# A change to a kernel

A Trainium2 kernel in Tile. Each change is traced through the code before it is run; then its result is given, and at the end why.

## The inputs

From the reference program:

~~~python
kernel_name = 'mk_seq_preln_d1_jaxref_r8_1b1e2f'
_drawn_inputs = setup_inputs
def setup_inputs(seed: int=0):
    np.random.seed(seed)
    _w = jnp.asarray
    def _L0_attn_setup():
        import jax, jax.numpy as jnp
        import numpy as np
        B, T, D = (2, 256, 128)
        H = 16
        HD = D // H
        key = jax.random.key(seed)
        ks = jax.random.split(key, 6)
        s = D ** (-0.5)
        x = jax.random.normal(ks[0], (B, T, D), dtype=jnp.float32)
        Wq = jax.random.normal(ks[1], (D, D), dtype=jnp.float32) * s
        Wk = jax.random.normal(ks[2], (D, D), dtype=jnp.float32) * s
        Wv = jax.random.normal(ks[3], (D, D), dtype=jnp.float32) * s
        Wo = jax.random.normal(ks[4], (D, D), dtype=jnp.float32) * s
        bo = jnp.zeros((D,), dtype=jnp.float32)
        return {'x': x, 'Wq': Wq, 'Wk': Wk, 'Wv': Wv, 'Wo': Wo, 'bo': bo}
    _L0_attn_in = _L0_attn_setup()
    def _L0_ffn_setup():
        import jax, jax.numpy as jnp
        import numpy as np
        TEMPERATURE = 1.0
        TOPK = 2
        key = jax.random.key(seed)
        ks = jax.random.split(key, 6)
        S, B, H, F, E = (256, 4, 128, 512, 8)
        x = jax.random.normal(ks[0], (S, B, H), dtype=jnp.float32)
        gate_w = jax.random.normal(ks[1], (E, H), dtype=jnp.float32) * (1.0 / np.sqrt(H))
        w1 = jax.random.normal(ks[2], (E, H, F), dtype=jnp.float32) * (1.0 / np.sqrt(H))
        b1 = jnp.zeros((E, F), dtype=jnp.float32)
        w2 = jax.random.normal(ks[3], (E, F, H), dtype=jnp.float32) * (1.0 / np.sqrt(F))
        b2 = jnp.zeros((E, H), dtype=jnp.float32)
        return {'x': x, 'gate_w': gate_w, 'w1': w1, 'b1': b1, 'w2': w2, 'b2': b2}
    _L0_ffn_in = _L0_ffn_setup()
    _d = {'L0_attn_x': _L0_attn_in['x'], 'L0_attn_Wq': _L0_attn_in['Wq'], 'L0_attn_Wk': _L0_attn_in['Wk'], 'L0_attn_Wv': _L0_attn_in['Wv'], 'L0_attn_Wo': _L0_attn_in['Wo'], 'L0_attn_bo': _L0_attn_in['bo'], 'L0_ffn_gate_w': _L0_ffn_in['gate_w'], 'L0_ffn_w1': _L0_ffn_in['w1'], 'L0_ffn_b1': _L0_ffn_in['b1'], 'L0_ffn_w2': _L0_ffn_in['w2'], 'L0_ffn_b2': _L0_ffn_in['b2']}
    _x0 = _d['L0_attn_x']
    _d['L0_attn_x'] = jax.random.normal(jax.random.fold_in(jax.random.key(seed), 1), (8, 512, 128), dtype=_x0.dtype)
    del _x0
    return _d
def setup_inputs(seed=0):
    import zlib
    import numpy as np
    out = dict(_drawn_inputs(seed))
    spreads = {'L0_attn_bo': (0.0, 0.1), 'L0_ffn_b1': (0.0, 0.274), 'L0_ffn_b2': (0.0, 0.1)}
    factors = {}
    for name, (base, spread) in spreads.items():
        noise = np.random.default_rng([zlib.crc32(name.encode()), seed]).standard_normal(out[name].shape)
        drawn = base * np.exp(spread * noise) if base else spread * noise
        out[name] = jnp.asarray(drawn.astype(out[name].dtype))
    for name, factor in factors.items():
        out[name] = (out[name] * factor).astype(out[name].dtype)
    return out
~~~

## The kernel

This version passes the check below.

~~~python
from contextlib import ExitStack
import concourse.bass as bass
import concourse.tile as tile
from concourse import mybir
from concourse.bass import ts
from concourse.masks import make_identity, make_causal_mask
from concourse._compat import with_exitstack
F32 = mybir.dt.float32
F32R = mybir.dt.float32r
I32 = mybir.dt.int32
BF16 = mybir.dt.bfloat16
AF = mybir.ActivationFunctionType
ALU = mybir.AluOpType
AX = mybir.AxisListType
PSUM = bass.MemoryType.PSUM
DRAM = bass.MemoryType.DRAM
P = 128
EPS = 1e-5
NEG = -1e30
HIGH = -4096
@with_exitstack
def preln_attn_moe(ctx: ExitStack, tc: tile.TileContext, x, wq, wk, wv, wo, bo,
                   gate_w, w1, b1, w2, b2, out):
    nc = tc.nc
    B, T, D = x.shape
    E, _, F = w1.shape
    H, HD = 16, 8
    NT = T // P
    G, HG = 4, 4
    NP = H // 2
    FC = F // P
    SCALE = HD ** -0.5
    KS, KT = 62, 64
    LEAD = 0.65
    S_UNITS = (((3, 0),), ((0, 0), (2, P)), ((1, 0),))
    T_UNITS = (((0, 0),), ((1, 0), (3, 3 * P)), ((2, 0),))
    GROUPS = ((0, 1, 2, 3), (4, 5, 6), (7,))
    def tiles_of(n):
        return (2 * n * T + E * (P - 1)) // P
    MAXT = max(tiles_of(len(g)) for g in GROUPS)
    WB1, WB2 = 2 * F, 2 * F + FC
    WROW = WB2 + D
    const = ctx.enter_context(tc.tile_pool(name="const", bufs=1))
    work = ctx.enter_context(tc.tile_pool(name="work", bufs=2))
    small = ctx.enter_context(tc.tile_pool(name="small", bufs=2))
    dram = ctx.enter_context(tc.tile_pool(name="dram", bufs=2, space=DRAM))
    slots = ctx.enter_context(tc.tile_pool(name="slots", bufs=1, space=DRAM))
    ps_sc = ctx.enter_context(tc.tile_pool(name="ps_sc", bufs=2, space=PSUM))
    ps_mm = ctx.enter_context(tc.tile_pool(name="ps_mm", bufs=2, space=PSUM))
    ps_o = ctx.enter_context(tc.tile_pool(name="ps_o", bufs=1, space=PSUM))
    ps_y = ctx.enter_context(tc.tile_pool(name="ps_y", bufs=1, space=PSUM))
    def load_x(b):
        t = work.tile([P, NT, D], F32, tag="x", name=f"x_{b}", bufs=3)
        nc.sync.dma_start(out=t, in_=x[b].rearrange("(c p) d -> p c d", p=P))
        return t
    xt = {0: load_x(0)}
    def load_w(w, name):
        t = const.tile([P, D], F32, tag=name, name=name)
        nc.sync.dma_start(out=t, in_=w)
        return t
    wq_sb, wk_sb = load_w(wq, "wq_sb"), load_w(wk, "wk_sb")
    wv_sb, wo_sb = load_w(wv, "wv_sb"), load_w(wo, "wo_sb")
    bo_sb = const.tile([P, D], F32, tag="bo", name="bo_sb")
    nc.sync.dma_start(out=bo_sb, in_=bo.partition_broadcast(P))
    ident = const.tile([P, P], F32, tag="ident", name="ident")
    make_identity(nc, ident)
    ident_bf = const.tile([P, P], BF16, tag="identbf", name="ident_bf")
    nc.vector.tensor_copy(ident_bf, ident)
    mask = const.tile([P, P], F32, tag="mask", name="mask")
    make_causal_mask(nc, mask, mask_val=NEG)
    mask_bf = const.tile([P, 2, P], BF16, tag="maskbf", name="mask_bf")
    for k in range(2):
        nc.vector.tensor_copy(mask_bf[:, k, :], mask)
    mhalf = const.tile([P, NT], F32, tag="mhalf", name="mhalf")
    nc.gpsimd.memset(mhalf, -0.5)
    ones = const.tile([P, 32], F32, tag="ones", name="ones")
    nc.vector.memset(ones, 1.0)
    rev = const.tile([P, NT, E], F32, tag="rev", name="rev")
    q2_buf, k2_buf, va_buf = [], [], []
    def packed_buffers(k):
        q2 = const.tile([P, NP, T], F32R, tag=f"q2{k}", name=f"q2{k}")
        k2 = const.tile([P, NP, T], F32R, tag=f"k2{k}", name=f"k2{k}")
        nc.vector.memset(q2.bitcast(F32), 0.0)
        nc.gpsimd.memset(k2.bitcast(F32), 0.0)
        for u in range(2):
            nc.scalar.dma_start(
                out=k2[64 * u + KS : 64 * u + KT].bitcast(F32).rearrange(
                    "p n t -> p (n t)"
                ).rearrange("p (a r) -> p a r", r=32),
                in_=ones[0:2].unsqueeze(1).to_broadcast([2, NP * T // 32, 32]),
            )
        q2_buf.append(q2)
        k2_buf.append(k2)
        va = const.tile([P, NT, H, 32], F32, tag=f"va{k}", name=f"va{k}")
        nc.gpsimd.memset(va, 0.0)
        nc.gpsimd.memset(va[:, :, :, HD : HD + 1], 1.0)
        va_buf.append(va)
    packed_buffers(0)
    def mm_tile(name):
        return ps_mm.tile([P, T], F32, tag="mm", name=name)
    lower_bf = const.tile([P, P], BF16, tag="lowerbf", name="lower_bf")
    ones_bf = const.tile([P, P], BF16, tag="onesbf", name="ones_bf")
    number = const.tile([1, MAXT, E], F32, tag="number", name="number")
    zero = const.tile([P, D], F32, tag="zero", name="zero")
    gwT = const.tile([P, E], F32, tag="gwT", name="gwT")
    b1T = const.tile([P, E, FC], F32, tag="b1T", name="b1T")
    wrows = slots.tile([E, P, WROW], F32, tag="wrows", name="wrows")
    xs, ys = [], []
    for k, g in enumerate(GROUPS):
        n = tiles_of(len(g))
        xs.append(slots.tile([n * P, D], F32, tag=f"xs{k}", name=f"xs{k}"))
        ys.append(slots.tile([n * P, D], F32, tag=f"ys{k}", name=f"ys{k}"))
    def setup():
        yield -0.62
        packed_buffers(1)
        yield -0.5
        nc.gpsimd.memset(lower_bf, 1.0)
        nc.gpsimd.affine_select(
            out=lower_bf, in_=lower_bf, pattern=[[1, P]], compare_op=ALU.is_gt,
            fill=0.0, base=0, channel_multiplier=-1,
        )
        nc.gpsimd.memset(ones_bf, 1.0)
        nc.gpsimd.iota(
            number, pattern=[[1, MAXT], [0, E]], base=0, channel_multiplier=0,
            allow_small_or_imprecise_dtypes=True,
        )
        nc.gpsimd.memset(zero, 0.0)
        for e in range(E):
            nc.gpsimd.memset(rev[:, :, e : e + 1], float(E - e))
        gw_raw = const.tile([E, D], F32, tag="gwraw", name="gw_raw")
        nc.sync.dma_start(out=gw_raw, in_=gate_w)
        b1_raw = const.tile([E * FC, P], F32, tag="b1raw", name="b1_raw")
        nc.sync.dma_start(out=b1_raw, in_=b1.rearrange("e (c f) -> (e c) f", f=P))
        yield 0.4
        for dst, src, n in ((gwT, gw_raw, E), (b1T, b1_raw, E * FC)):
            pt = mm_tile(f"setup_{dst.name}")
            nc.tensor.transpose(pt[:, :n], src, ident[:n, :n])
            nc.vector.tensor_copy(
                dst if n == E else dst.rearrange("p e c -> p (e c)"), pt[:, :n]
            )
        yield 0.5
        nc.sync.dma_start(
            out=wrows[:, :, WB1:WB2].rearrange("e p c -> p e c"), in_=b1T
        )
        nc.sync.dma_start(
            out=wrows[:, :, WB2:].rearrange("e p h -> p e h"),
            in_=b2.partition_broadcast(P),
        )
        for e in range(E):
            yield 0.6 + 0.3 * e
            nc.sync.dma_start(out=wrows[e, :, 0:F], in_=w1[e])
            nc.sync.dma_start(
                out=wrows[e, :, F : 2 * F].rearrange("p (c h) -> p c h", c=FC),
                in_=w2[e].rearrange("(c p) h -> p c h", p=P),
            )
        for k in range(len(GROUPS)):
            yield 3.1 + 0.3 * k
            nc.sync.dma_start(
                out=xs[k].rearrange("(c p) d -> p c d", p=P),
                in_=zero.unsqueeze(1).to_broadcast([P, xs[k].shape[0] // P, D]),
            )
    def layernorm_T(src, name, t):
        stats = small.tile([P, NT, 6], F32, tag="stats", name=f"stats_{name}")
        mv = small.tile([P, NT, 2], F32, tag="mv", name=f"mv_{name}")
        for c in range(NT):
            nc.vector.bn_stats(stats[:, c, :], src[:, c, :])
            nc.vector.bn_aggr(mv[:, c, :], stats[:, c, :])
        rstd = small.tile([P, NT], F32, tag="rstd", name=f"rstd_{name}")
        ve = small.tile([P, NT], F32, tag="ve", name=f"ve_{name}")
        nc.vector.tensor_scalar(ve, mv[:, :, 1], EPS, None, ALU.add)
        nc.gpsimd.tensor_tensor(rstd, ve, mhalf, ALU.pow)
        yield t[0]
        xn = work.tile(
            [P, NT, D], F32, tag=f"xn{name[0]}", name=f"xn_{name}",
            bufs=1 if name[0] == "a" else 5,
        )
        for c in range(NT):
            nc.vector.tensor_scalar(
                xn[:, c, :], src[:, c, :], mv[:, c, 0:1], rstd[:, c : c + 1],
                ALU.subtract, ALU.mult,
            )
        yield t[1]
        pt = mm_tile(f"xnTp_{name}")
        for c in range(NT):
            nc.tensor.transpose(pt[:, ts(c, P)], xn[:, c, :], ident)
        xnT = work.tile([P, T], F32, tag=f"xnT{name[0]}", name=f"xnT_{name}", bufs=1)
        nc.scalar.copy(xnT, pt)
        return xn, xnT
    packed, shifted, attended, added = set(), set(), set(), set()
    def project():
        for b in range(B):
            yield b - 1.8
            if b > 0:
                xt[b] = load_x(b)
            yield b - 1.30
            _, xnT = yield from layernorm_T(xt[b], f"a{b}", (b - 1.27, b - 1.23))
            yield b - 1.20
            half = work.tile([P, 4, T], F32, tag="half", name=f"half_{b}", bufs=1)
            halves = dram.tile([4, P, T], F32, tag="halves", name=f"halves_{b}")
            for s, w in enumerate((wq_sb, wk_sb)):
                pq = mm_tile(f"pq_{b}_{s}")
                nc.tensor.matmul(pq, lhsT=w, rhs=xnT, start=True, stop=True)
                hi, lo = half[:, 2 * s, :], half[:, 2 * s + 1, :]
                nc.vector.tensor_scalar(
                    hi.bitcast(I32), pq.bitcast(I32), HIGH, None, ALU.bitwise_and
                )
                nc.vector.tensor_tensor(lo, pq, hi, ALU.subtract)
                yield b - 1.16 + 0.06 * s
                nc.sync.dma_start(
                    out=halves[2 * s : 2 * s + 2].rearrange("s p t -> p s t"),
                    in_=half[:, 2 * s : 2 * s + 2, :],
                )
            nc.gpsimd.tensor_tensor(
                xt[b], xt[b], bo_sb.unsqueeze(1).to_broadcast([P, NT, D]), ALU.add
            )
            assert b < 2 or (b - 2, G - 1, 2) in shifted
            yield b - 0.99
            assert b < 2 or (b - 2, G - 1) in attended
            for s, (dst, order) in enumerate(
                ((q2_buf[b % 2], (0, 0, 1, 1)), (k2_buf[b % 2], (0, 1, 0, 1)))
            ):
                for c, l in enumerate(order):
                    nc.sync.dma_start(
                        out=dst[c::8].bitcast(F32),
                        in_=halves[2 * s + l].rearrange("(n r) t -> r n t", n=NP),
                    )
            packed.add(b)
            yield b - 0.85
            assert b < 2 or b - 2 in added
            pv = mm_tile(f"pv_{b}")
            for c in range(NT):
                nc.tensor.matmul(
                    pv[:, ts(c, P)], lhsT=xnT[:, ts(c, P)], rhs=wv_sb, start=True,
                    stop=True,
                )
            nc.scalar.copy(
                va_buf[b % 2].rearrange("p c h r -> p (c h) r")[:, :, 0:HD],
                pv.rearrange("p (n d) -> p n d", d=HD),
            )
    def shifts():
        late = []
        def transposed(b, g, nh):
            pt = mm_tile(f"nmTp_{b}_{g}")
            nc.tensor.transpose(
                pt[:32, :P], nh.rearrange("p u n t l -> p (u n t l)"), ident
            )
            nmT = small.tile([32, P], F32, tag="nmT", name=f"nmT_{b}_{g}")
            nc.scalar.copy(nmT, pt[:32, :P])
            late.append(lambda: rows(b, g, nmT))
        def rows(b, g, nmT):
            for u in range(2):
                for l in range(2):
                    r = 64 * u + KS + l
                    nc.sync.dma_start(
                        out=q2_buf[b % 2][r : r + 1, 2 * g : 2 * g + 2].bitcast(F32),
                        in_=nmT[16 * u + l : 16 * u + 16 : 2],
                    )
            shifted.add((b, g, 2))
        for b in range(B):
            for g in range(G):
                t0 = b - LEAD + g / G
                yield t0
                assert b in packed
                q2, k2 = q2_buf[b % 2], k2_buf[b % 2]
                nm = small.tile([P, 2, 2, NT], F32, tag="nm", name=f"nm_{b}_{g}")
                for pr in range(2):
                    n = 2 * g + pr
                    for i, unit in enumerate(S_UNITS):
                        yield t0 + (3 * pr + i) / 24
                        ps = ps_sc.tile([P, 2, T], F32, tag="sc", name=f"s_{b}_{n}_{i}")
                        for u in range(2):
                            r = slice(64 * u, 64 * u + KS)
                            for t, at in unit:
                                W = (t + 1) * P
                                nc.tensor.matmul(
                                    ps[:, u, at : at + W], lhsT=q2[r, n, ts(t, P)],
                                    rhs=k2[r, n, :W], start=(at == 0), stop=False,
                                    skip_group_check=True,
                                )
                        m = len(unit)
                        for u in range(2):
                            if m == 1:
                                t, _ = unit[0]
                                dst = ps[:, u, ts(t, P)]
                            else:
                                dst = ps[:, u, :].rearrange(
                                    "p (a q) -> p a q", q=P
                                )[:, 0:4:3, :]
                            nc.tensor.matmul(
                                dst, lhsT=ident_bf,
                                rhs=mask_bf if m == 2 else mask_bf[:, 0, :],
                                start=False, stop=True, skip_group_check=True,
                            )
                        for t, at in unit:
                            nc.vector.tensor_reduce(
                                nm[:, :, pr, t],
                                ps[:, :, at : at + (t + 1) * P],
                                AX.X, ALU.max, negate=True,
                            )
                        if late:
                            late.pop(0)()
                nh = small.tile([P, 2, 2, NT, 2], F32, tag="nh", name=f"nh_{b}_{g}")
                nc.vector.tensor_scalar(
                    nh[:, :, :, :, 0].bitcast(I32), nm.bitcast(I32), HIGH, None,
                    ALU.bitwise_and,
                )
                nc.vector.tensor_tensor(
                    nh[:, :, :, :, 1], nm, nh[:, :, :, :, 0], ALU.subtract
                )
                late.append(lambda b=b, g=g, nh=nh: transposed(b, g, nh))
        while late:
            late.pop(0)()
            yield B - LEAD + 0.05
    x1, x1d = {}, {}
    def attend():
        products, late, on, po_of = [], [], {}, {}
        def go_on():
            ready = late[:1]
            del late[:1]
            if products:
                products.pop(0)()
            for step in ready:
                step()
        def product(b, g, pts, unit, first, last):
            va = va_buf[b % 2]
            if first:
                po_of[b, g] = ps_o.tile([P, T], F32, tag="po", name=f"po_{b}_{g}")
            po = po_of[b, g]
            for j, at in unit:
                for pr in range(2):
                    for u in range(2):
                        h = 2 * pr + u
                        nc.tensor.matmul(
                            po[32 * h : 32 * h + 32, j * P :],
                            lhsT=va[:, j, HG * g + h, :],
                            rhs=pts[pr][:, u, at : at + T - j * P],
                            start=(first and j == 0), stop=(last and j == 2),
                        )
            if last:
                ob = work.tile([P, T], F32, tag="ob", name=f"ob_{b}_{g}", bufs=1)
                nc.scalar.copy(ob, po)
                late.append(lambda: divide(b, ob, g))
                if g == G - 1:
                    added.add(b)
        def divide(b, ob, g):
            if g == 0:
                on[b] = work.tile([P, NT, D], F32, tag="on", name=f"on_{b}", bufs=1)
            pt = mm_tile(f"oqp_{b}_{g}")
            for t in range(NT):
                nc.tensor.transpose(pt[:, ts(t, P)], ob[:, ts(t, P)], ident)
            oq = pt.rearrange("p (k r) -> p k r", r=32)
            rd = small.tile([P, NT * HG], F32, tag="rd", name=f"rd_{b}_{g}")
            nc.vector.reciprocal(rd, oq[:, :, HD])
            nc.vector.tensor_tensor(
                on[b].rearrange("p t (g h d) -> p t g h d", g=G, h=HG)[:, :, g],
                pt.rearrange("p (t h r) -> p t h r", t=NT, h=HG)[:, :, :, 0:HD],
                rd.rearrange("p (t h) -> p t h", t=NT).unsqueeze(3).to_broadcast(
                    [P, NT, HG, HD]
                ),
                ALU.mult,
            )
            if g == G - 1:
                late.append(lambda: out_T(b))
        def out_T(b):
            pt = mm_tile(f"oTp_{b}")
            for t in range(NT):
                nc.tensor.transpose(pt[:, ts(t, P)], on[b][:, t, :], ident)
            oT = work.tile([P, T], F32, tag="oT", name=f"oT_{b}", bufs=1)
            nc.scalar.copy(oT, pt)
            late.append(lambda: out_project(b, oT))
        def out_project(b, oT):
            pp = mm_tile(f"pp_{b}")
            for t in range(NT):
                nc.tensor.matmul(
                    pp[:, ts(t, P)], lhsT=oT[:, ts(t, P)], rhs=wo_sb, start=True,
                    stop=True,
                )
            x1[b] = work.tile([P, NT, D], F32, tag="x1", name=f"x1_{b}")
            nc.vector.tensor_tensor(
                x1[b], pp.rearrange("p (c d) -> p c d", c=NT), xt[b], ALU.add
            )
        for b in range(B):
            for g in range(G):
                yield b + g / G
                assert (b, g, 2) in shifted
                q2, k2 = q2_buf[b % 2], k2_buf[b % 2]
                for i, unit in enumerate(T_UNITS):
                    pts = []
                    for pr in range(2):
                        yield b + g / G + (2 * i + pr + 0.5) / 24
                        n = 2 * g + pr
                        ps = ps_sc.tile([P, 2, T], F32, tag="sc", name=f"st_{b}_{n}_{i}")
                        for u in range(2):
                            r = slice(64 * u, 64 * u + KT)
                            for j, at in unit:
                                nc.tensor.matmul(
                                    ps[:, u, at : at + T - j * P],
                                    lhsT=k2[r, n, ts(j, P)], rhs=q2[r, n, j * P :],
                                    start=(at == 0), stop=True, skip_group_check=True,
                                )
                        W = sum(T - j * P for j, _ in unit)
                        pt = work.tile(
                            [P, 2, T], F32, tag="pt", name=f"pt_{b}_{n}_{i}", bufs=4
                        )
                        nc.scalar.activation(
                            pt[:, :, :W], ps[:, :, :W], AF.Exp, scale=SCALE
                        )
                        for j, at in unit:
                            d = pt[:, :, at : at + P]
                            nc.gpsimd.affine_select(
                                out=d, in_=d, pattern=[[0, 2], [1, P]],
                                compare_op=ALU.is_ge, fill=0.0, base=0,
                                channel_multiplier=-1,
                            )
                        pts.append(pt)
                        go_on()
                    products.append(lambda b=b, g=g, pts=pts, unit=unit, i=i: product(
                        b, g, pts, unit, i == 0, i == 2))
                attended.add((b, g))
        t = B
        while products or late:
            t += 0.5 / 24
            yield t
            go_on()
    gate = const.tile([P, B, 2, NT], F32, tag="gate", name="gate")
    pick = const.tile([P, B, 2, NT * E], F32, tag="pick", name="pick")
    rank = const.tile([P, B, NT * E], F32, tag="rank", name="rank")
    xn2, carry, slot, owner, scatters = {}, {}, {}, {}, {}
    V = nc.vector
    def route():
        for b in range(B):
            group = next(g for g in GROUPS if b in g)
            now = [b + 1.26]
            def soon():
                now[0] += 0.035
                return now[0]
            yield now[0]
            x1d[b] = dram.tile([P, NT, D], F32, tag="x1d", name=f"x1d_{b}", bufs=B)
            nc.sync.dma_start(out=x1d[b], in_=x1[b])
            xn2[b], x2T = yield from layernorm_T(x1[b], f"f{b}", (soon(), soon()))
            yield soon()
            pl = mm_tile(f"pl_{b}")
            for c in range(NT):
                nc.tensor.matmul(
                    pl[:, c * E : (c + 1) * E], lhsT=x2T[:, ts(c, P)], rhs=gwT,
                    start=True, stop=True,
                )
            def t8(tag, dtype=F32):
                return small.tile([P, NT, E], dtype, tag=tag, name=f"{tag}_{b}", bufs=1)
            def t1(tag):
                return small.tile([P, NT], F32, tag=tag, name=f"{tag}_{b}", bufs=1)
            def wide(a):
                return a.unsqueeze(2).to_broadcast([P, NT, E])
            lg = pl[:, : NT * E].rearrange("p (c e) -> p c e", e=E)
            mx = t1("mx")
            V.tensor_reduce(mx, lg, AX.X, ALU.max)
            ls = t8("ls")
            V.tensor_tensor(ls, lg, wide(mx), ALU.subtract)
            ex = t8("ex")
            nc.scalar.activation(ex, ls, AF.Exp)
            yield soon()
            sm = t1("sm")
            V.tensor_reduce(sm, ex, AX.X, ALU.add)
            rs = t1("rs")
            V.reciprocal(rs, sm)
            pb = t8("pb")
            V.tensor_tensor(pb, ex, wide(rs), ALU.mult)
            left = pb
            for k in range(2):
                m = gate[:, b, k, :]
                V.tensor_reduce(m, left, AX.X, ALU.max)
                eq = t8(f"eq{k}")
                V.tensor_tensor(eq, left, wide(m), ALU.is_equal)
                V.tensor_tensor(eq, eq, rev, ALU.mult)
                km = t1(f"km{k}")
                V.tensor_reduce(km, eq, AX.X, ALU.max)
                f = pick[:, b, k, :].rearrange("p (c e) -> p c e", e=E)
                V.tensor_tensor(f, eq, wide(km), ALU.is_equal)
                if k == 0:
                    left = t8("left")
                    V.scalar_tensor_tensor(left, f, -2.0, pb, ALU.mult, ALU.add)
                yield soon()
            sel = t8("sel", BF16)
            V.tensor_tensor(
                sel.rearrange("p c e -> p (c e)"), pick[:, b, 0, :], pick[:, b, 1, :],
                ALU.add,
            )
            before = small.tile([P, NT + 1, E], BF16, tag="before", name=f"before_{b}")
            if b == group[0]:
                V.memset(before[:, 0, :], 0.0)
            else:
                V.tensor_copy(before[:, 0, :], carry[b - 1])
            for c in range(NT):
                V.tensor_tensor(
                    before[:, c + 1, :], before[:, c, :], sel[:, c, :], ALU.add
                )
            carry[b] = before[:, NT, :]
            yield soon()
            pr = mm_tile(f"pr_{b}")
            nc.tensor.matmul(
                pr[:, : NT * E], lhsT=lower_bf, rhs=sel.rearrange("p c e -> p (c e)"),
                start=True, stop=False,
            )
            nc.tensor.matmul(
                pr[:, : NT * E], lhsT=ones_bf,
                rhs=before[:, 0:NT, :].rearrange("p c e -> p (c e)"), start=False,
                stop=True,
            )
            V.tensor_copy(rank[:, b, :], pr[:, : NT * E])
            if b == group[-1]:
                yield soon()
                yield from dispatch(GROUPS.index(group), soon)
    def dispatch(k, soon):
        group = GROUPS[k]
        b0, n = group[0], len(group)
        nt = tiles_of(n)
        pc = mm_tile(f"pc_{k}")
        nc.tensor.matmul(
            pc[:, :E], lhsT=ones_bf, rhs=carry[group[-1]], start=True, stop=True
        )
        def row(tag, dtype=F32):
            return small.tile([P, E], dtype, tag=tag, name=f"{tag}_{k}", bufs=1)
        up = row("up", I32)
        V.tensor_scalar(up, pc[:, :E], float(P - 1), None, ALU.add)
        V.tensor_scalar(up, up, 7, None, ALU.arith_shift_right)
        tiles = row("tiles")
        V.tensor_copy(tiles, up)
        ends = row("ends")
        V.tensor_tensor_scan(ends, ones[:, :E], tiles, 0.0, ALU.mult, ALU.add)
        first = row("first")
        V.tensor_tensor(first, ends, tiles, ALU.subtract)
        V.tensor_scalar(first, first, float(P), None, ALU.mult)
        at = small.tile([P, n * NT, E], F32, tag="at", name=f"at_{k}", bufs=1)
        V.tensor_tensor(
            at, rank[:, b0 : b0 + n, :].rearrange("p b (c e) -> p (b c) e", e=E),
            first.unsqueeze(1).to_broadcast([P, n * NT, E]), ALU.add,
        )
        slot[k] = small.tile([P, 2, n * NT], I32, tag="slot", name=f"slot_{k}")
        yield soon()
        for j in range(2):
            mine = small.tile(
                [P, n * NT, E], F32, tag="mine", name=f"mine_{k}_{j}", bufs=1
            )
            V.tensor_tensor(
                mine.rearrange("p (b c) e -> p b (c e)", b=n),
                at.rearrange("p (b c) e -> p b (c e)", b=n),
                pick[:, b0 : b0 + n, j, :], ALU.mult,
            )
            place = small.tile(
                [P, n * NT], F32, tag="place", name=f"place_{k}_{j}", bufs=1
            )
            V.tensor_reduce(place, mine, AX.X, ALU.add)
            V.tensor_copy(slot[k][:, j, :], place)
        yield soon()
        past = small.tile([1, nt, E], F32, tag="past", name=f"past_{k}", bufs=1)
        V.tensor_tensor(
            past, ends[0:1].unsqueeze(1).to_broadcast([1, nt, E]), number[:, :nt, :],
            ALU.is_le,
        )
        own = small.tile([1, nt], F32, tag="own", name=f"own_{k}", bufs=1)
        V.tensor_reduce(own, past, AX.X, ALU.add)
        owner[k] = small.tile([1, nt], I32, tag="owner", name=f"owner_{k}")
        V.tensor_scalar(owner[k], own, float(E - 1), None, ALU.min)
        sent = []
        for i in range(n * NT):
            yield now_plus(soon, 0.03 if k < len(GROUPS) - 1 else 0.0)
            for j in range(2):
                ins = nc.gpsimd.indirect_dma_start(
                    out=xs[k],
                    out_offset=bass.IndirectOffsetOnAxis(
                        ap=slot[k][:, j, i : i + 1], axis=0
                    ),
                    in_=xn2[b0 + i // NT][:, i % NT, :], in_offset=None,
                )
                for other in sent:
                    tc.declare_no_dep(
                        ins.ins, other, reason="every token and choice has its own slot"
                    )
                sent.append(ins.ins)
        scatters[k] = sent
    def now_plus(soon, more):
        return soon() + more - 0.035 if more else soon()
    def experts():
        for k, group in enumerate(GROUPS):
            t0, pace = TILES_AT[k]
            yield t0
            yield from expert_tiles(k, group, t0, pace)
    def expert_tiles(k, group, t0, pace):
        nt = tiles_of(len(group))
        wt, yo = {}, {}
        def fetch(i):
            if i < nt:
                e = nc.sync.value_load(owner[k][0:1, i : i + 1], min_val=0, max_val=E - 1)
                wt[i] = work.tile([P, WROW], F32, tag="wt", name=f"wt_{k}_{i}", bufs=4)
                nc.sync.dma_start(
                    out=wt[i],
                    in_=wrows[bass.ds(e, 1)].rearrange("o p w -> p (o w)"),
                )
        def rows(q):
            return slice(4 * q * P, min(4 * q + 4, nt) * P)
        def second(i, hT):
            q, a = divmod(i, 4)
            if a == 0:
                yo[q] = work.tile([P, 4, D], F32, tag="yo", name=f"yo_{k}_{q}")
            py = ps_y.tile([P, D], F32, tag="py", name=f"py_{k}_{i}")
            for c in range(FC):
                nc.tensor.matmul(
                    py, lhsT=hT[:, c, :], rhs=wt[i][:, F + c * D : F + (c + 1) * D],
                    start=(c == 0), stop=(c == FC - 1),
                )
            nc.vector.tensor_tensor(yo[q][:, a, :], py, wt[i][:, WB2:], ALU.add)
        def store(i):
            q, a = divmod(i, 4)
            if a == 3 or i == nt - 1:
                nc.sync.dma_start(
                    out=ys[k][rows(q)].rearrange("(a p) h -> p a h", p=P),
                    in_=yo[q][:, : a + 1, :],
                )
        def gather(q):
            m = min(4, nt - 4 * q)
            xg = work.tile([P, 4, D], F32, tag="xg", name=f"xg_{k}_{q}")
            ins = nc.sync.dma_start(
                out=xg[:, :m, :], in_=xs[k][rows(q)].rearrange("(a p) d -> p a d", p=P)
            )
            for other in scatters[k]:
                tc.add_manual_dep(
                    ins.ins, other.name,
                    mybir.DependencyInfo(
                        mybir.DependencyClass.Sync, mybir.DependencyReason.DATA
                    ),
                    reason="rows of any scatter may stand here",
                )
            return xg
        def transposed(q, xg):
            m = min(4, nt - 4 * q)
            pt = mm_tile(f"xgTp_{k}_{q}")
            for j in range(m):
                nc.tensor.transpose(pt[:, ts(j, P)], xg[:, j, :], ident)
            t = work.tile([P, T], F32, tag="xgT", name=f"xgT_{k}_{q}")
            nc.scalar.copy(t[:, : m * P], pt[:, : m * P])
            return t
        for i in range(3):
            fetch(i)
        xg = gather(0)
        yield t0 + 0.1
        nxt = transposed(0, xg)
        late = None
        for i in range(nt):
            q, a = divmod(i, 4)
            if a == 0:
                xgT = nxt
                if 4 * q + 4 < nt:
                    xg = gather(q + 1)
            t = t0 + 0.1 + pace * (i + 1)
            yield t
            ph = mm_tile(f"ph_{k}_{i}")
            for c in range(FC):
                nc.tensor.matmul(
                    ph[:, ts(c, P)], lhsT=wt[i][:, ts(c, P)], rhs=xgT[:, ts(a, P)],
                    start=True, stop=True,
                )
            hT = work.tile([P, FC, P], F32, tag="hT", name=f"hT_{k}_{i}")
            for c in range(FC):
                bias = wt[i][:, WB1 + c : WB1 + c + 1]
                if c < 2:
                    nc.scalar.activation(hT[:, c, :], ph[:, ts(c, P)], AF.Relu, bias=bias)
                else:
                    nc.vector.tensor_scalar(
                        hT[:, c, :], ph[:, ts(c, P)], bias, 0.0, ALU.add, ALU.max
                    )
            yield t + 0.4 * pace
            if i > 0:
                second(*late)
            late = (i, hT)
            yield t + 0.7 * pace
            if i > 0:
                store(i - 1)
            fetch(i + 3)
            if a == 2 and 4 * q + 4 < nt:
                nxt = transposed(q + 1, xg)
        t += pace
        yield t
        second(*late)
        yield t + 0.2 * pace
        store(nt - 1)
        for s, b in enumerate(group):
            ot = work.tile([P, NT, D], F32, tag="ot", name=f"ot_{b}")
            nc.sync.dma_start(out=ot, in_=x1d[b])
            for c in range(NT):
                for j in range(2):
                    y = work.tile([P, D], F32, tag="y", name=f"y_{b}_{c}_{j}", bufs=4)
                    nc.gpsimd.indirect_dma_start(
                        out=y, out_offset=None, in_=ys[k],
                        in_offset=bass.IndirectOffsetOnAxis(
                            ap=slot[k][:, j, s * NT + c : s * NT + c + 1], axis=0
                        ),
                    )
                    V.scalar_tensor_tensor(
                        ot[:, c, :], y, gate[:, b, j, c : c + 1], ot[:, c, :],
                        ALU.mult, ALU.add,
                    )
                t += 0.03
                yield t
            nc.sync.dma_start(out=out[b].rearrange("(c p) d -> p c d", p=P), in_=ot)
    TILES_AT = ((5.2, 0.085), (8.45, 0.05), (10.2, 0.05))
    lanes = []
    for gen in (setup(), project(), shifts(), attend(), route(), experts()):
        lanes.append([next(gen), len(lanes), gen])
    while lanes:
        lane = min(lanes)
        try:
            lane[0] = max(lane[0], next(lane[2]))
        except StopIteration:
            lanes.remove(lane)
_INS = ['L0_attn_x', 'L0_attn_Wq', 'L0_attn_Wk', 'L0_attn_Wv', 'L0_attn_Wo', 'L0_attn_bo',
        'L0_ffn_gate_w', 'L0_ffn_w1', 'L0_ffn_b1', 'L0_ffn_w2', 'L0_ffn_b2']
_OUTS = [((8, 512, 128), 'float32')]
def kernel(**inputs):
    import numpy as _np
    import concourse.bacc as _bacc
    import concourse.tile as _tile
    from concourse import mybir as _mybir
    from concourse.bass_utils import run_bass_kernel_spmd as _run
    nc = _bacc.Bacc("TRN2", target_bir_lowering=False, num_devices=1)
    arrays, args = {}, []
    for name in _INS:
        a = _np.ascontiguousarray(inputs[name])
        arrays[f"in_{name}_dram"] = a
        args.append(nc.dram_tensor(f"in_{name}_dram", a.shape, _mybir.dt.from_np(a.dtype), kind="ExternalInput").ap())
    for i, (shape, dtype) in enumerate(_OUTS):
        dt = _mybir.dt.from_np(_np.dtype(dtype))
        args.append(nc.dram_tensor(f"out_{i}_dram", shape, dt, kind="ExternalOutput").ap())
    with _tile.TileContext(nc) as tc:
        preln_attn_moe(tc, *args)
    r = _run(nc, [arrays], core_ids=[0])
    return r.results[0]["out_0_dram"]
~~~

## The check

Each version is built for the chip and then run in the instruction-level simulator with its race detector on. The run must end, and the outputs must be finite and agree with the reference within bounds. A version can fail by a data race, a semaphore race, a deadlock, NaN or inf, wrong values, a read of memory that it has not written, or a refusal by the build. The simulator fills memory that was never written with NaN and refuses most reads of bytes that still belong to an earlier tile. Tile gives a tile its slot at its first write; tiles of one tag take their slots in the order in which the code first writes them, while other ready work may be reordered; a deadlock over slots is found when the kernel is built.

## Change 1, to the kernel above

~~~diff
--- before.py
+++ after.py
@@ -34,7 +34,7 @@
     LEAD = 0.65
     S_UNITS = (((3, 0),), ((0, 0), (2, P)), ((1, 0),))
     T_UNITS = (((0, 0),), ((1, 0), (3, 3 * P)), ((2, 0),))
-    GROUPS = ((0, 1, 2, 3), (4, 5, 6), (7,))
+    GROUPS = ((0, 1, 2, 3), (4, 5), (6,), (7,))
     def tiles_of(n):
         return (2 * n * T + E * (P - 1)) // P
     MAXT = max(tiles_of(len(g)) for g in GROUPS)
@@ -82,19 +82,20 @@
         k2 = const.tile([P, NP, T], F32R, tag=f"k2{k}", name=f"k2{k}")
         nc.vector.memset(q2.bitcast(F32), 0.0)
         nc.gpsimd.memset(k2.bitcast(F32), 0.0)
-        for u in range(2):
-            nc.scalar.dma_start(
-                out=k2[64 * u + KS : 64 * u + KT].bitcast(F32).rearrange(
-                    "p n t -> p (n t)"
-                ).rearrange("p (a r) -> p a r", r=32),
-                in_=ones[0:2].unsqueeze(1).to_broadcast([2, NP * T // 32, 32]),
-            )
         q2_buf.append(q2)
         k2_buf.append(k2)
         va = const.tile([P, NT, H, 32], F32, tag=f"va{k}", name=f"va{k}")
         nc.gpsimd.memset(va, 0.0)
         nc.gpsimd.memset(va[:, :, :, HD : HD + 1], 1.0)
         va_buf.append(va)
+    def ones_rows(k):
+        for u in range(2):
+            nc.sync.dma_start(
+                out=k2_buf[k][64 * u + KS : 64 * u + KT].bitcast(F32).rearrange(
+                    "p n t -> p (n t)"
+                ).rearrange("p (a r) -> p a r", r=32),
+                in_=ones[0:2].unsqueeze(1).to_broadcast([2, NP * T // 32, 32]),
+            )
     packed_buffers(0)
     def mm_tile(name):
         return ps_mm.tile([P, T], F32, tag="mm", name=name)
@@ -111,9 +112,12 @@
         xs.append(slots.tile([n * P, D], F32, tag=f"xs{k}", name=f"xs{k}"))
         ys.append(slots.tile([n * P, D], F32, tag=f"ys{k}", name=f"ys{k}"))
     def setup():
-        yield -0.62
+        yield -1.08
         packed_buffers(1)
+        yield -0.95
+        ones_rows(0)
         yield -0.5
+        ones_rows(1)
         nc.gpsimd.memset(lower_bf, 1.0)
         nc.gpsimd.affine_select(
             out=lower_bf, in_=lower_bf, pattern=[[1, P]], compare_op=ALU.is_gt,
@@ -216,14 +220,19 @@
             assert b < 2 or (b - 2, G - 1, 2) in shifted
             yield b - 0.99
             assert b < 2 or (b - 2, G - 1) in attended
-            for s, (dst, order) in enumerate(
-                ((q2_buf[b % 2], (0, 0, 1, 1)), (k2_buf[b % 2], (0, 1, 0, 1)))
-            ):
-                for c, l in enumerate(order):
-                    nc.sync.dma_start(
-                        out=dst[c::8].bitcast(F32),
-                        in_=halves[2 * s + l].rearrange("(n r) t -> r n t", n=NP),
-                    )
+            parts = 2 if b == 0 else 1
+            for part in range(parts):
+                n = slice(part * NP // parts, (part + 1) * NP // parts)
+                for s, (dst, order) in enumerate(
+                    ((q2_buf[b % 2], (0, 0, 1, 1)), (k2_buf[b % 2], (0, 1, 0, 1)))
+                ):
+                    for c, l in enumerate(order):
+                        nc.sync.dma_start(
+                            out=dst[c::8, n].bitcast(F32),
+                            in_=halves[2 * s + l].rearrange(
+                                "(n r) t -> r n t", n=NP
+                            )[:, n],
+                        )
             packed.add(b)
             yield b - 0.85
             assert b < 2 or b - 2 in added
@@ -312,6 +321,15 @@
             late.pop(0)()
             yield B - LEAD + 0.05
     x1, x1d = {}, {}
+    selects = [None]
+    def after_selects(ins):
+        tc.add_manual_dep(
+            ins.ins, selects[0].ins.name,
+            mybir.DependencyInfo(
+                mybir.DependencyClass.NoSync, mybir.DependencyReason.DATA
+            ),
+            reason="the selects traced before it go first",
+        )
     def attend():
         products, late, on, po_of = [], [], {}, {}
         def go_on():
@@ -407,7 +425,7 @@
                         )
                         for j, at in unit:
                             d = pt[:, :, at : at + P]
-                            nc.gpsimd.affine_select(
+                            selects[0] = nc.gpsimd.affine_select(
                                 out=d, in_=d, pattern=[[0, 2], [1, P]],
                                 compare_op=ALU.is_ge, fill=0.0, base=0,
                                 channel_multiplier=-1,
@@ -535,7 +553,7 @@
             at, rank[:, b0 : b0 + n, :].rearrange("p b (c e) -> p (b c) e", e=E),
             first.unsqueeze(1).to_broadcast([P, n * NT, E]), ALU.add,
         )
-        slot[k] = small.tile([P, 2, n * NT], I32, tag="slot", name=f"slot_{k}")
+        slot[k] = small.tile([P, 2, n * NT], I32, tag="slot", name=f"slot_{k}", bufs=len(GROUPS))
         yield soon()
         for j in range(2):
             mine = small.tile(
@@ -559,7 +577,7 @@
         )
         own = small.tile([1, nt], F32, tag="own", name=f"own_{k}", bufs=1)
         V.tensor_reduce(own, past, AX.X, ALU.add)
-        owner[k] = small.tile([1, nt], I32, tag="owner", name=f"owner_{k}")
+        owner[k] = small.tile([1, nt], I32, tag="owner", name=f"owner_{k}", bufs=len(GROUPS))
         V.tensor_scalar(owner[k], own, float(E - 1), None, ALU.min)
         sent = []
         for i in range(n * NT):
@@ -572,6 +590,7 @@
                     ),
                     in_=xn2[b0 + i // NT][:, i % NT, :], in_offset=None,
                 )
+                after_selects(ins)
                 for other in sent:
                     tc.declare_no_dep(
                         ins.ins, other, reason="every token and choice has its own slot"
@@ -662,7 +681,7 @@
             hT = work.tile([P, FC, P], F32, tag="hT", name=f"hT_{k}_{i}")
             for c in range(FC):
                 bias = wt[i][:, WB1 + c : WB1 + c + 1]
-                if c < 2:
+                if i % 2 == 0:
                     nc.scalar.activation(hT[:, c, :], ph[:, ts(c, P)], AF.Relu, bias=bias)
                 else:
                     nc.vector.tensor_scalar(
@@ -683,35 +702,55 @@
         second(*late)
         yield t + 0.2 * pace
         store(nt - 1)
+        t += 0.08
+        pending, fresh = [], []
+        def add_up():
+            for ot, y, b, j, c in pending:
+                V.scalar_tensor_tensor(
+                    ot[:, c, :], y, gate[:, b, j, c : c + 1], ot[:, c, :],
+                    ALU.mult, ALU.add,
+                )
+                if c == NT - 1 and j == 1:
+                    nc.sync.dma_start(
+                        out=out[b].rearrange("(c p) d -> p c d", p=P), in_=ot
+                    )
         for s, b in enumerate(group):
+            yield t
             ot = work.tile([P, NT, D], F32, tag="ot", name=f"ot_{b}")
             nc.sync.dma_start(out=ot, in_=x1d[b])
             for c in range(NT):
+                yield t
+                fresh = []
                 for j in range(2):
-                    y = work.tile([P, D], F32, tag="y", name=f"y_{b}_{c}_{j}", bufs=4)
-                    nc.gpsimd.indirect_dma_start(
+                    y = work.tile([P, D], F32, tag="y", name=f"y_{b}_{c}_{j}", bufs=6)
+                    ins = nc.gpsimd.indirect_dma_start(
                         out=y, out_offset=None, in_=ys[k],
                         in_offset=bass.IndirectOffsetOnAxis(
                             ap=slot[k][:, j, s * NT + c : s * NT + c + 1], axis=0
                         ),
                     )
-                    V.scalar_tensor_tensor(
-                        ot[:, c, :], y, gate[:, b, j, c : c + 1], ot[:, c, :],
-                        ALU.mult, ALU.add,
-                    )
-                t += 0.03
-                yield t
-            nc.sync.dma_start(out=out[b].rearrange("(c p) d -> p c d", p=P), in_=ot)
-    TILES_AT = ((5.2, 0.085), (8.45, 0.05), (10.2, 0.05))
+                    after_selects(ins)
+                    fresh.append((ot, y, b, j, c))
+                add_up()
+                pending = fresh
+                t += 0.04
+        yield t
+        add_up()
+    TILES_AT = ((5.25, 0.04), (6.95, 0.04), (8.02, 0.03), (8.85, 0.03))
+    ORDERED = {
+        mybir.EngineType.PE, mybir.EngineType.Activation, mybir.EngineType.DVE,
+        mybir.EngineType.SP,
+    }
     lanes = []
-    for gen in (setup(), project(), shifts(), attend(), route(), experts()):
-        lanes.append([next(gen), len(lanes), gen])
-    while lanes:
-        lane = min(lanes)
-        try:
-            lane[0] = max(lane[0], next(lane[2]))
-        except StopIteration:
-            lanes.remove(lane)
+    with tc.manual_schedule(engines=ORDERED):
+        for gen in (setup(), project(), shifts(), attend(), route(), experts()):
+            lanes.append([next(gen), len(lanes), gen])
+        while lanes:
+            lane = min(lanes)
+            try:
+                lane[0] = max(lane[0], next(lane[2]))
+            except StopIteration:
+                lanes.remove(lane)
 _INS = ['L0_attn_x', 'L0_attn_Wq', 'L0_attn_Wk', 'L0_attn_Wv', 'L0_attn_Wo', 'L0_attn_bo',
         'L0_ffn_gate_w', 'L0_ffn_w1', 'L0_ffn_b1', 'L0_ffn_w2', 'L0_ffn_b2']
 _OUTS = [((8, 512, 128), 'float32')]
~~~

### Trace

1. The hunks in order.
- `GROUPS` becomes four groups. It touches `tiles_of`, the DRAM tags `xs0..3` and `ys0..3`, and every index by `k`.
- The ones rows (partitions 62, 63, 126, 127) of `k2` move from the scalar queue to SP, into `ones_rows(k)`. `packed_buffers(1)` runs at -1.08.
- The packing DMAs of batch 0 are split into two halves over `n`.
- `after_selects` adds a NoSync edge from the latest `affine_select` to each indirect DMA.
- Tags `slot` and `owner` get 4 buffers.
- The bias and relu step picks its engine by `i % 2`.
- The combine is delayed by one step through `pending`, and `y` gets 6 buffers.
- `TILES_AT` has four entries. The lanes run under `tc.manual_schedule` for PE, Activation, DVE and SP.

2. Group sizes: 4 batches give (4096+1016)//128 = 39 tiles, 2 give 3064//128 = 23, 1 gives 2040//128 = 15. Can a slot index pass the end? The tiles in use are at most (1024+8·127)/128 = 15.94, hence 15, for one batch. For two the bound is 3064/128 = 23.9, hence 23. The scatter stays inside `xs[k]`. `MAXT` is still 39, so `number[:, :nt, :]` fits. The last quad of 23 has `m = 3`, and of 15 also 3; `nxt` for it is made at `a == 2` of the quad before. `TILES_AT` has one entry per group.

3. Zero fill: `yield 3.1 + 0.3 * k` gives 3.1, 3.4, 3.7, 4.0. The first scatter is traced near 4.64, so every row of `xs` is written before scatter and gather. `ys[k]` is stored for all `nt` tiles.

4. Do `owner[k]` and `scatters[k]` exist when `experts` starts? Group 0: `now` starts at 4.26, reaches 4.54 before `dispatch`, and 4.61 after its two `soon()` yields. Sixteen more end at 4.61+0.56 = 5.17, below 5.25. Group 1: 6.61+8·0.035 = 6.89, below 6.95. Group 2: 7.61+0.14 = 7.75, below 8.02. Group 3: 8.75, below 8.85. No KeyError, and each gather sees its full `scatters[k]`. Route's batch 4 starts at 5.26, after 5.17, so the route lane does not slip.

5. Ones rows. `ones_rows(0)` is traced at -0.95 and `ones_rows(1)` at -0.5. Rows 62 and 63 are first read by `k2[r, n, ts(j, P)]` with `KT`, at 0 and 1. The score pass at -0.65 uses only `KS` = 62 rows. `memset(k2)` is traced earlier in both cases, at `packed_buffers(0)` and -1.08. The packing DMAs write partitions c::8 with c in 0..3, while 62 mod 8 = 6 and 63 mod 8 = 7. No overlap with the rows packed at -0.99.

6. Batch 0 packing: `n` is 0:4, then 4:8. The destination `dst[c::8, n]` is [16, 4, 512] and the source, `r n t` cut on n, is the same. Both halves are traced before `packed.add(b)`. For other batches the slice is 0:8. The keyword `n=NP` is separate from the local `n`.

7. Four engines now run in trace order. Does any tag's new tile get its first write before the last traced access to the tile whose slot it needs? That would be a deadlock if that access depends on work traced after the write on the same ordered engine. The `mm` tiles (2 banks) and `sc` tiles are each allocated, filled and evacuated between two yields, in every lane (`pq`, `pv`, `pl`, `pr`, `pc`, `ph`, `oqp`, `xgTp`). `py` too. `po` is copied to `ob` in its last `product`, before the next first one.

8. Longer lifetimes. `x`, 3 buffers: `x_3` is loaded at 1.2. `x_0` is last read in `out_project(0)`. At 1.021 the last product runs, 1.0625 `divide`, 1.104 `out_T`, 1.146 `out_project`. So 1.146 < 1.2, narrow, but it repeats identically for every b. `pt`, 4 buffers: when unit i takes its first tile, two are held by unit i-1, and `products.pop(0)()` frees them in that `go_on`. `x1`, 2 buffers: written at b+1.146, last read at about b+1.295, reused at b+3.146. `xnf`, 5 buffers: `xn_f5` needs batch 0's scatters, all traced by 5.17.

9. Expert tags. `wt`, 4 buffers: `fetch(i+3)` in trip i takes the slot of i-1, whose `second` was traced earlier in that trip. `hT`, 2: i+1 is written while i is live, then `second(i)` frees it before i+2. `xg`, `xgT`, `yo`, 2 each: the quad before the previous one is finished. At the last trip, `second(*late)` and `store(nt - 1)` precede the next group's fetches.

10. Lane overlap: group 0's tiles end near 6.95 and its combine runs from 7.03 to 7.67. `slot_2` is first written near 7.6 while `slot_0` is still read. Two buffers would block the ordered DVE there; with `bufs=len(GROUPS)` each group has its own slot. `owner` too has one slot per group, though its reads by group 0 are all traced before 7.6. Group 1's early yields are clamped to 7.67 by `max(lane[0], ...)`, which only bunches its tiles.

11. Combine. In trip c, two `y` tiles are gathered, `add_up()` consumes the previous two, then `pending = fresh`. At most 4 of 6 `y` are live. The first trip has `pending` empty, the last is drained by the final `add_up()`. `add_up` reads the enclosing `pending` at call time and its `b`, `c` are local. A batch's final pair is added in the next batch's c=0 trip, into the `ot` carried in the tuple, then stored at `c == NT - 1 and j == 1`. `ot` has 2 buffers, and batch b+2's load follows batch b's store. Every pair is added once.

12. `after_selects`: first call near 4.64, when `selects[0]` is set since about 0.02. Source and target are both on Pool and the source is always traced earlier, so no cycle. The edge gives order only; no data passes between the select's `pt` and the DMA's operands. Data edges for `xn2`, `slot`, `ys` and `y` are derived from their accesses, and the gather of `xs` keeps its explicit Sync edges. Pool is not in `ORDERED`, but each of its waits points at earlier traced work.

13. Relu split: even tiles use ScalarE for all four chunks, odd tiles VectorE with `add, max`. Same values; the Trainium skill (PSUM page) says two engines on one bank and quadrant collide, and this version puts only one reading engine on each `ph`.

14. Space: const is about 93,300 bytes per partition, work 99,392 with six `y`, small roughly 7,000. About 200,000 bytes against the skill's SBUF figure of about 208 KiB (212,992). PSUM is 4+2+1+1 = 8 banks, unchanged.

15. What `manual_schedule` does inside is not printed. On the printed lines, no ordered engine waits on work traced after it. The riskiest new access is the delayed combine together with the ordered DVE writing `slot_2` while `slot_0` is in use, closed by `bufs=len(GROUPS)`; a narrow margin is 1.146 against 1.2 for `x`. No fault was found, so a pass is expected.

Verdict before the run: it passes the check (chance of passing: 87 in 100).

### Result

The version passed the check. It also gave the right result on a Trainium2 chip.

## Why change 1 passed

A near version deadlocked:

~~~text
DeadlockException: Deadlock detected!
Tile slot_2_6646 (needed by I-6658, InstTensorCopy from kernel.py::553) is waiting for a slot of tag 'slot' of pool 'small' (bufs=2); all of that tag's slots are held by slot_0_3246, slot_1_5973.
Tile py_0_38_6698 (needed by I-6699, InstMatmult from kernel.py::607) is waiting for a slot of tag 'py' of pool 'ps_y' (bufs=1); all of that tag's slots are held by py_0_37_6686.
If the tiles on a line above must be live at the same time, raise bufs= for their tag or give some of them another tag.
  line 734, in kernel: with _tile.TileContext(nc) as tc:
~~~

From that version to this one (the hunks that bear on the fault; 9 others are left out):

~~~diff
--- before.py
+++ after.py
@@ -35,5 +35,5 @@
     S_UNITS = (((3, 0),), ((0, 0), (2, P)), ((1, 0),))
     T_UNITS = (((0, 0),), ((1, 0), (3, 3 * P)), ((2, 0),))
-    GROUPS = ((0, 1, 2, 3), (4, 5, 6), (7,))
+    GROUPS = ((0, 1, 2, 3), (4, 5), (6,), (7,))
     def tiles_of(n):
         return (2 * n * T + E * (P - 1)) // P
@@ -536,5 +554,5 @@
             first.unsqueeze(1).to_broadcast([P, n * NT, E]), ALU.add,
         )
-        slot[k] = small.tile([P, 2, n * NT], I32, tag="slot", name=f"slot_{k}")
+        slot[k] = small.tile([P, 2, n * NT], I32, tag="slot", name=f"slot_{k}", bufs=len(GROUPS))
         yield soon()
         for j in range(2):
@@ -684,11 +703,26 @@
         yield t + 0.2 * pace
         store(nt - 1)
+        t += 0.08
+        pending, fresh = [], []
+        def add_up():
+            for ot, y, b, j, c in pending:
+                V.scalar_tensor_tensor(
+                    ot[:, c, :], y, gate[:, b, j, c : c + 1], ot[:, c, :],
+                    ALU.mult, ALU.add,
+                )
+                if c == NT - 1 and j == 1:
+                    nc.sync.dma_start(
+                        out=out[b].rearrange("(c p) d -> p c d", p=P), in_=ot
+                    )
         for s, b in enumerate(group):
+            yield t
             ot = work.tile([P, NT, D], F32, tag="ot", name=f"ot_{b}")
             nc.sync.dma_start(out=ot, in_=x1d[b])
             for c in range(NT):
+                yield t
+                fresh = []
                 for j in range(2):
-                    y = work.tile([P, D], F32, tag="y", name=f"y_{b}_{c}_{j}", bufs=4)
-                    nc.gpsimd.indirect_dma_start(
+                    y = work.tile([P, D], F32, tag="y", name=f"y_{b}_{c}_{j}", bufs=6)
+                    ins = nc.gpsimd.indirect_dma_start(
                         out=y, out_offset=None, in_=ys[k],
                         in_offset=bass.IndirectOffsetOnAxis(
@@ -696,16 +730,20 @@
                         ),
                     )
-                    V.scalar_tensor_tensor(
-                        ot[:, c, :], y, gate[:, b, j, c : c + 1], ot[:, c, :],
-                        ALU.mult, ALU.add,
-                    )
-                t += 0.03
-                yield t
-            nc.sync.dma_start(out=out[b].rearrange("(c p) d -> p c d", p=P), in_=ot)
-    TILES_AT = ((5.2, 0.085), (8.45, 0.05), (10.2, 0.05))
+                    after_selects(ins)
+                    fresh.append((ot, y, b, j, c))
+                add_up()
+                pending = fresh
+                t += 0.04
+        yield t
+        add_up()
+    TILES_AT = ((5.25, 0.04), (6.95, 0.04), (8.02, 0.03), (8.85, 0.03))
+    ORDERED = {
+        mybir.EngineType.PE, mybir.EngineType.Activation, mybir.EngineType.DVE,
+        mybir.EngineType.SP,
+    }
     lanes = []
-    for gen in (setup(), project(), shifts(), attend(), route(), experts()):
-        lanes.append([next(gen), len(lanes), gen])
-    with tc.manual_schedule():
+    with tc.manual_schedule(engines=ORDERED):
+        for gen in (setup(), project(), shifts(), attend(), route(), experts()):
+            lanes.append([next(gen), len(lanes), gen])
         while lanes:
             lane = min(lanes)
~~~

The weakest place is the third `slot` tile. Route traces the write of `slot_2` on in-order DVE at 7.575, while group 0's gathers through `slot_0` are traced from 7.03 up to a last trip at 7.63. `bufs=len(GROUPS)` gives each of the four groups its own slot, so that write waits for no slot.

The near version shows what this prevents. With `bufs=2` and `TILES_AT` starting at `(5.2, 0.085)`, `slot_2` (I-6658, a TensorCopy) was traced at 8.575. Group 0 was still in its tiles: `second(37)` came at 8.649, `second(38)` at 8.70, and the gathers that read `slot_0` later still. I-6658 held DVE. The DVE add that reads `py_0_37` stood behind it, as the ids suggest (6658 before 6686). So `py_0_38` never got the single `py` buffer, and the gathers that would free `slot_0` were never reached.

The rule comes from the code and the message: on an engine kept in trace order, a tile's first write must not wait for a slot whose last reader depends on work traced later on that engine. In this version two buffers would likely have meant only a wait (not run): after 7.575 only the trips at 7.59 and 7.63 still read `slot_0`, their four `y` tiles fit the 6 buffers beside the two pending, and those gathers need no DVE work traced after 7.575. The four buffers remove the wait altogether. The near version's deadlock arose in the build, so nothing of it reached a chip.

The trace in hindsight. The forecast was right. Step 10 decided it: it set the write of `slot_2` near 7.6 against group 0's combine from 7.03 to 7.67 and closed it with `bufs=len(GROUPS)`. The near version's message names this very pair. Step 10's "would block" says too much if it is read as a deadlock: with two buffers the write at 7.575 would wait for gathers that need no later DVE work. Steps 7 to 9, the tag lifetimes under trace order, recount correctly, with `out_project` at 1.146 against the load at 1.2; so does step 11, with 4 of 6 `y` live. The space sums of step 14 for const (93,328 bytes) and work (99,392) also recount. Step 15 rested on the unprinted inside of `manual_schedule`; the pass settles that doubt for this kernel, and the chip run agrees on the output.

To carry over. When a change fixes an engine to trace order, or retimes lanes under such an order, compare for each shared tag the trace time of a new tile's first write with the last reader of the tile whose slot it takes, and give the tag as many buffers as tiles overlap.
